# A change to a kernel

A Trainium2 kernel in raw Bass. Each change is traced through the code before it is run; then its result is given, and at the end why.

## The inputs

From the reference program:

~~~python
kernel_name = 'mk_seq_preln_d1_jaxref_r8_1b211a'
~~~

The reference program's inputs, by name, type and shape:

~~~text
L0_attn_out: float32 [8, 512, 128]
L0_attn_W_write: float32 [128, 128]
L0_attn_W_read: float32 [128, 128]
L0_attn_W_alpha: float32 [1, 128]
L0_attn_W_beta: float32 [1, 128]
L0_attn_A_log: float32 [1]
L0_attn_dt_bias: float32 [1]
L0_ffn_Wr: float32 [128, 8]
L0_ffn_br: float32 [8]
L0_ffn_W1: float32 [8, 128, 512]
L0_ffn_b1: float32 [8, 512]
L0_ffn_W2: float32 [8, 512, 128]
L0_ffn_b2: float32 [8, 128]
~~~

## The kernel

This version passes the check below. Parts that the changes do not touch are left out, as marked.

~~~python
from contextlib import ExitStack
import concourse.bass as bass
from concourse import mybir
P = 128
TILES = 4
LEVELS = 7
LN_EPS = 1e-5
TOP_P = 0.8
X_SCALE = 16.0
FAR = 1e30
RSQRT_SEED = float(0x5F3759DF)
ALU = mybir.AluOpType
ACT = mybir.ActivationFunctionType
AX_X = mybir.AxisListType.X
F32 = mybir.dt.float32
F16 = mybir.dt.float16
BF16 = mybir.dt.bfloat16
I32 = mybir.dt.int32
RMAX = bass.bass_isa.ReduceOp.max
def preln_layer(nc, x_in, W_write, W_read, W_alpha, W_beta, A_log, dt_bias, Wr, br, W1, b1, W2, b2, out):
    B, T, D = x_in.shape
    E, _, F = W1.shape
    N = T // P
    H = B // TILES
    G = N * B
    FB = F // P
# ... lines 27 to 31 left out
    with ctx:
        def sb(name, shape, dt=F32):
            return ctx.enter_context(nc.sbuf_tensor(name, shape, dt))
        def sem(name):
            return ctx.enter_context(nc.semaphore(name))
        x_all = sb("x_all", [P, N, B, D])
        rkT_all = sb("rkT_all", [P, B, 1 + T])
        w1f = sb("w1f", [P, E, F])
        w2f = sb("w2f", [P, E, FB, D])
        w1p = sb("w1p", [P, 2, E, F], F16)
# ... lines 42 to 60 left out
        after = sb("after", [P, P])
# ... lines 62 to 72 left out
        wmax = sb("wmax", [P, 8])
        wsq = sb("wsq", [P, 4])
        rk = [sb(f"rk{h}", [P, TILES, D]) for h in range(H)]
        wkx = [sb(f"wkx{h}", [P, TILES, P + 1]) for h in range(H)]
# ... lines 77 to 81 left out
        V = [sb(f"V{h}", [P, TILES, D]) for h in range(H)]
        LT = [sb(f"LT{h}", [P, TILES, P]) for h in range(H)]
        intraT = [sb(f"intraT{h}", [P, TILES, P]) for h in range(H)]
        X = [sb(f"X{h}", [P, TILES, P]) for h in range(H)]
        XT = [sb(f"XT{h}", [P, TILES, P]) for h in range(H)]
        Tn = [sb(f"Tn{h}", [P, TILES, P]) for h in range(H)]
        R = [sb(f"R{h}", [P, TILES, D]) for h in range(H)]
        vnew = [sb(f"vnew{h}", [P, TILES, D]) for h in range(H)]
        oT = [sb(f"oT{h}", [P, TILES, P]) for h in range(H)]
        S = [sb(f"S{h}", [P, TILES, D]) for h in range(H)]
        xn = rk
        xp = [sb(f"xp{h}", [P, 2, TILES, P], F16) for h in range(H)]
        w2words = w2f[:, :, :, :].rearrange("p e c d -> p (e c d)")
        squares = (w2p[:, :, :, :, :].rearrange("p a e c d -> p (a e c d)").bitcast(F32),
                   w1p[:, :, :, :].rearrange("p a e f -> p (a e f)").bitcast(F32))
        hf = [w2words[:, 512 * i:512 * (i + 1)] for i in range(2)]
        hp = [w1f[:, E // 2 * i:E // 2 * (i + 1), :].rearrange("p e f -> p (e f)").bitcast(F16).rearrange(
            "p (a c t) -> p a c t", a=2, c=FB) for i in range(2)]
        mst = sb("mst", [P, TILES, 6])
# ... lines 101 to 113 left out
        bank = [ctx.enter_context(nc.psum_tensor(f"bank{i}", [P, 512], F32)) for i in range(8)]
        tl = lambda b: bank[b][:, :].rearrange("p (t c) -> p t c", t=TILES)
        def gq(bk):
            return [bank[b][:, 0:2 * (P + 1)].rearrange("p (t c) -> p t c", t=2) for b in bk[1:3]]
        ATT = (0, 1, 2)
        ATT_FIRST = ((0, 1, 2), (4, 5, 6))
        PREP, UP, DOWN = 3, (4, 5), (6, 7)
        TURN = (3, 4)
        ZC = (3, 7)
        zc = lambda b, lo, hi: bank[ZC[b]][:, 2 * lo:2 * hi].rearrange("p (g c) -> p c g", c=2)
        sums = lambda b, k, lo, hi: bank[ZC[b]][:, 2 * G + k * (hi - lo):2 * G + (k + 1) * (hi - lo)]
        PART = ((0, B), (B, G))
        x_landed = [sem(f"x_landed{n}") for n in range(N)]
        small_landed = sem("small_landed")
        w1_landed, w2_landed = sem("w1_landed"), sem("w2_landed")
        ident_ready, tri_ready, consts = sem("ident_ready"), sem("tri_ready"), sem("consts")
        pool_link, dve_link, act_link = sem("pool_link"), sem("dve_link"), sem("act_link")
# ... lines 131 to 137 left out
        base_ready = sem("base_ready")
        scale_ready, w_squares, small_scaled = sem("scale_ready"), sem("w_squares"), sem("small_scaled")
        att = [{k: sem(f"att{h}_{k}") for k in
                ("wkx", "ldU", "wkT_ps", "wkt", "gq_ps", "B_ps", "expB", "D_ps", "dec", "rkd", "V_ps", "V", "WS_ps",
# ... lines 142 to 148 left out
        def done(n, h, per=1, k=0):
            return n * (H * per) + (h * per + k + 1)
        def nth(n, per=1, k=0):
            return n * per + (k + 1)
# ... lines 153 to 156 left out
        NSMALL = 10
        UNITS = E * FB
        DOWN_LAG, GATHER_LAG = FB + 1, 2 * FB + 1
        FIRST_ROUTER = ((7, 8), (9, 10, 11), (12, 13), (14, 15), (16, 17), (18, 19, 20, 21), (22, 23, 24, 25, 26))
        LATER = {7: (0,), 8: (1, 2), 9: (3, 4), **{s + 5: (s,) for s in range(5, 27)}}
        T_AT = [6 + 2 * k for k in range(1, LEVELS)]
        TURN_AT = [t + 2 for t in T_AT[:-1]]
        @block.sync
        def _(sp):
# ... lines 166 to 170 left out
            for n in range(1, N):
                sp.dma_start(x_all[:, n, :, :], x_v[n]).then_inc(x_landed[n], 16)
            sp.dma_start(w1f[:, :, :], W1.rearrange("e h f -> h e f")).then_inc(w1_landed, 16)
            for e in range(E):
                sp.dma_start(w2f[:, e, :, :], W2[e].rearrange("(c p) h -> p c h", p=P)).then_inc(w2_landed, 16)
            with sp.Fori(0, N) as n:
                for h in range(H):
# ... lines 178 to 182 left out
        def _(pool):
            count = [0]
            def link(ins):
                count[0] += 1
                ins.then_inc(pool_link, 1)
                pool.wait_ge(pool_link, count[0])
            link(pool.memset(ident[:, :], 0.0))
            pool.affine_select(out=ident[:, :], in_=ident[:, :], compare_op=ALU.not_equal, fill=1.0, base=0,
                               pattern=[[-1, P]], channel_multiplier=1).then_inc(ident_ready, 1)
            pool.memset(rkT_all[:, :, 0:1], 0.0).then_inc(zero_done, 1)
# ... lines 193 to 196 left out
            link(pool.memset(after[:, :], 1.0))
            pool.affine_select(out=upto[:, :], in_=upto[:, :], compare_op=ALU.is_ge, fill=0.0, base=0,
                               pattern=[[1, P]], channel_multiplier=-1)
            pool.affine_select(out=after[:, :], in_=after[:, :], compare_op=ALU.is_gt, fill=0.0, base=0,
                               pattern=[[-1, P]], channel_multiplier=1).then_inc(tri_ready, 1)
            pool.memset(ones_b[:, :], 1.0)
# ... lines 203 to 206 left out
            link(pool.memset(join[:, :, :], 0.0))
            pool.affine_select(out=ident_b[:, :], in_=ident_b[:, :], compare_op=ALU.not_equal, fill=1.0, base=0,
                               pattern=[[-1, P]], channel_multiplier=1)
            pool.affine_select(out=after_b[:, :], in_=after_b[:, :], compare_op=ALU.is_gt, fill=0.0, base=0,
                               pattern=[[-1, P]], channel_multiplier=1)
            pool.affine_select(out=far_b[:, :], in_=far_b[:, :], compare_op=ALU.is_gt, fill=-FAR, base=0,
                               pattern=[[1, P]], channel_multiplier=-1)
            pool.affine_select(out=ge_tri[:, :, :], in_=ge_tri[:, :, :], compare_op=ALU.is_ge, fill=0.0, base=0,
                               pattern=[[1, E], [-1, E]], channel_multiplier=0)
            v0 = join[:, 0, :].rearrange("p (c s) -> p c s", s=2)[:, :, 1]
            pool.affine_select(out=v0, in_=v0, compare_op=ALU.not_equal, fill=-1.0, base=0,
                               pattern=[[-2, P // 2]], channel_multiplier=1)
            for k in range(1, LEVELS):
                b = 1 << k
                v = join[:, k, :].rearrange("p (c s w) -> p c s w", s=2, w=b)[:, :, 0, :]
                link(pool.memset(v, -1.0))
                link(pool.affine_select(out=v, in_=v, compare_op=ALU.is_ge, fill=0.0, base=-b,
                                        pattern=[[-2 * b, P // (2 * b)], [0, b]], channel_multiplier=1))
                last = pool.affine_select(out=v, in_=v, compare_op=ALU.is_ge, fill=0.0, base=2 * b - 1,
                                          pattern=[[2 * b, P // (2 * b)], [0, b]], channel_multiplier=-1)
            last.then_inc(consts, 1)
            for h in range(H):
                pool.memset(S[h][:, :, :], 0.0).then_inc(zero_done, 1)
            def log_decays(n, h):
                for q in range(3):
                    ins = pool.tensor_tensor(ldU[h][:, q, :, :], upto[:, :].unsqueeze(1).to_broadcast([P, TILES, P]),
                                             bc(ldp[:, q, bass.ds(n * B + TILES * h, TILES)], P), ALU.mult)
                ins.then_inc(att[h]["ldU"], 1)
            def keys(n, h):
                a = att[h]
                pool.wait_ge(a["x1"], nth(n))
                pool.tensor_copy(wkx[h][:, :, :],
                                 rkT_all[:, TILES * h:TILES * h + TILES, bass.ds(n * P, P + 1)]).then_inc(a["wkx"], 1)
                log_decays(n, h)
            def decayed(n, h):
                pool.wait_ge(att[h]["expB"], nth(n))
                pool.tensor_tensor(rkd[h][:, :, :], wkx[h][:, :, 1:P + 1], expB[h][:, :, :],
                                   ALU.mult).then_inc(att[h]["rkd"], 1)
            def first_level(n, h):
                a = att[h]
                pool.wait_ge(a["LT"], nth(n))
                pool.tensor_tensor(Tn[h][:, :, :], LT[h][:, :, :],
                                   join[:, 0, :].unsqueeze(1).to_broadcast([P, TILES, P]), ALU.mult).then_inc(a["tmp0"], 1)
                pool.wait_ge(a["tmp0"], nth(n))
                pool.tensor_tensor(XT[h][:, :, :], Tn[h][:, :, :],
                                   ident[:, :].unsqueeze(1).to_broadcast([P, TILES, P]), ALU.add).then_inc(a["XT0"], 1)
# ... lines 253 to 259 left out
            KEYS_AFTER = E - 1
# ... lines 261 to 278 left out
        def _(act):
# ... lines 280 to 291 left out
            def keep_rkT(n, h):
                act.wait_ge(rkT_ps, done(n, h))
                src = tl(TURN[h] if n == 0 else TURN[0])
                if n == 0:
                    act.activation(wkx[h][:, :, 1:P + 1], src, ACT.Copy).then_inc(att[h]["wkx"], 1)
                first = P - 1 if n == 0 else 0
                act.activation(rkT_all[:, TILES * h:TILES * h + TILES, n * P + 1 + first:n * P + P + 1], src[:, :, first:P],
                               ACT.Copy).then_inc(rkT_sb, 1)
            def base(n, h, i):
                act.activation(xg(n, h)[:, i, :], xg(n, h)[:, i, :], ACT.Identity, scale=col(sc["one"], n, h, i),
                               bias=col(sc["nmr"], n, h, i)).then_inc(base_ready, 1)
            def gates_exp(p):
                lo, hi = PART[p]
                act.wait_ge(exp_in, 2 * p + 2)
                act.activation(s2["u"][:, :, lo:hi], s2["n"][:, :, lo:hi], ACT.Exp).then_inc(act_link, 1)
                act.activation(sc["num"][:, lo:hi], sc["mb"][:, lo:hi], ACT.Exp).then_inc(exp_out, 1)
                act.wait_ge(act_link, 2 + p)
                act.activation(sc["la"][:, lo:hi], s2["u"][:, 0, lo:hi], ACT.Ln, bias=1.0).then_inc(exp_out, 1)
            def decays_exp(p):
                lo, hi = PART[p]
                act.wait_ge(cum_ps, 3 * p + 3)
                for k, name in enumerate(("dexp", "ced", "tail")):
                    act.activation(sc[name][:, lo:hi], sums(p, k, lo, hi), ACT.Exp).then_inc(exp_out, 1)
            for h in range(H):
                keep_rkT(0, h)
            gates_exp(0)
            decays_exp(0)
            act.wait_ge(cols_ready, 1)
            def scaled(dst, bk, name, n, h):
                for i in range(TILES):
                    ins = act.activation(dst[h][:, i, :], tl(bk)[:, i, :], ACT.Copy, scale=col(sc[name], n, h, i))
                return ins
            def att_keys(n, h, bk):
                act.wait_ge(att[h]["wkT_ps"], nth(n))
                scaled(wkt, bk[0], "tail", n, h).then_inc(att[h]["wkt"], 1)
            def att_expB(n, h, bk):
                act.wait_ge(att[h]["B_ps"], nth(n))
                act.activation(expB[h][:, :, :], tl(bk[0]), ACT.Exp).then_inc(att[h]["expB"], 1)
            def att_dec(n, h, bk):
                act.wait_ge(att[h]["D_ps"], nth(n))
                act.activation(dec[h][:, :, :], tl(bk[0]), ACT.Exp).then_inc(att[h]["dec"], 1)
            def att_v(n, h, bk):
                act.wait_ge(att[h]["V_ps"], nth(n))
                scaled(V, bk[0], "nrm", n, h).then_inc(att[h]["V"], 1)
            def att_x0(n, h, bk):
                act.wait_ge(att[h]["X0_ps"], nth(n))
                act.activation(X[h][:, :, :], tl(bk[2]), ACT.Copy).then_inc(att[h]["X0"], 1)
            def att_xt(n, h, bk, k):
                act.wait_ge(att[h]["turn_ps"], nth(n, LEVELS - 2, k - 1))
                act.activation(XT[h][:, :, :], tl(bk[2]), ACT.Copy).then_inc(att[h]["XT"], 1)
            def att_vnew(n, h, bk):
                act.wait_ge(att[h]["VN_ps"], nth(n))
                scaled(vnew, bk[0], "beta", n, h).then_inc(att[h]["vnew"], 1)
            def att_oT(n, h, bk):
                act.wait_ge(att[h]["OT_ps"], nth(n))
                act.activation(oT[h][:, :, :], tl(bk[2]), ACT.Copy).then_inc(att[h]["oT"], 1)
            def weight_squares(k, w):
                half = E * F // 2
                for i in range(2):
                    act.activation(squares[k][:, i * half:(i + 1) * half], w[:, i * half:(i + 1) * half], ACT.Square,
                                   accum_out=wsq[:, 2 * k + i:2 * k + i + 1]).then_inc(w_squares, 1)
            def high_1(e):
                act.activation(w1p[:, 0, e, :], w1f[:, e, :], ACT.Copy, scale=wmax[:, 4:5]).then_inc(w1_hi, 1)
            def high_2(e):
                act.activation(w2p[:, 0, e, :, :], w2f[:, e, :, :], ACT.Copy, scale=wmax[:, 5:6]).then_inc(w2_hi, 1)
                act.activation(w2f[:, e, :, :], w2f[:, e, :, :], ACT.Copy, scale=wmax[:, 5:6]).then_inc(w2_hi, 1)
            BASE_AT = (9, 11, 13, 15)
            def att_at(u, n, h):
                bk = ATT
                if u == 0:
                    att_keys(n, h, bk)
                if u == 1:
                    att_expB(n, h, bk)
                if u == 3:
                    att_dec(n, h, bk)
                if u == 4:
                    att_v(n, h, bk)
                if u == 7:
                    att_x0(n, h, bk)
                if u in TURN_AT:
                    att_xt(n, h, bk, TURN_AT.index(u) + 1)
                if u in BASE_AT:
                    base(n, h, BASE_AT.index(u))
                if u == 20:
                    att_vnew(n, h, bk)
                if u == 21:
                    att_oT(n, h, bk)
            def prep_at(u, n, h):
                if u == 5:
                    act.wait_ge(m["xnT_ps"], done(n, h))
                    act.activation(xp[h][:, 0, :, :], tl(PREP), ACT.Copy, scale=X_SCALE).then_inc(m["xhi"], 1)
                if u == 10:
                    act.wait_ge(m["lg"], done(n, h))
                    act.activation(pe_[:, :, :], lg[:, :, :], ACT.Exp).then_inc(m["e"], 1)
                if u == 22:
                    act.wait_ge(m["gT_ps"], done(n, h))
                    act.activation(gT[h][:, :, :], bank[PREP][0:E, :].rearrange("p (t c) -> p t c", t=TILES),
                                   ACT.Copy).then_inc(m["gT"], 1)
            def slot(moe, prep, attn, before):
                n, h = moe
                for u in range(UNITS):
                    e, c = divmod(u, FB)
                    act.wait_ge(m["up_ps"], done(n, h, UNITS, u))
                    act.wait_ge(m["hlo"], done(n, h, UNITS, u))
                    act.activation(hf[u % 2], bank[UP[u % 2]][:, :], ACT.Relu, bias=b1s[:, e, c:c + 1]).then_inc(m["hf"], 1)
                    if c == 0:
                        act.wait_ge(m["dn_ps"], done(n, h, E, e))
                    act.activation(hp[e % 2][:, 0, c, :], bank[UP[u % 2]][:, :], ACT.Relu,
                                   bias=b1s[:, e, c:c + 1]).then_inc(m["hhi"], 1)
                    if attn:
                        att_at(u, *attn)
                    if before is None:
                        for stage in FIRST_ROUTER[u] if u < len(FIRST_ROUTER) else ():
                            prep_at(stage, *moe)
                    if prep:
                        for stage in (u,) if before else LATER.get(u, ()):
                            prep_at(stage, *prep)
            for stage in (att_keys, att_expB, att_dec, att_v):
                for h in range(H):
                    stage(0, h, ATT_FIRST[h])
            act.wait_ge(w1_landed, 16)
            att_x0(0, 0, ATT_FIRST[0])
            weight_squares(0, w1f[:, :, :].rearrange("p e f -> p (e f)"))
            att_x0(0, 1, ATT_FIRST[1])
            act.wait_ge(w2_landed, 16 * E)
            weight_squares(1, w2words)
            keep_rkT(1, 0)
            act.wait_ge(rk_made, H)
            for k in range(1, LEVELS - 1):
                for h in range(H):
                    att_xt(0, h, ATT_FIRST[h], k)
                if k == 1:
                    keep_rkT(1, 1)
                    keep_rkT(2, 0)
                    for i in range(TILES):
                        base(0, 0, i)
                if k == 2:
                    keep_rkT(2, 1)
                    keep_rkT(3, 0)
                    act.wait_ge(scale_ready, 3)
                    act.wait_ge(w_squares, 4)
                    high_1(0)
                    high_1(1)
                if k == 3:
                    keep_rkT(3, 1)
                    high_1(2)
                    high_2(0)
                    high_1(3)
                if k == 4:
                    gates_exp(1)
                    high_2(1)
                    high_1(4)
                    high_2(2)
                if k == 5:
                    decays_exp(1)
                    high_1(5)
            att_vnew(0, 0, ATT_FIRST[0])
            high_1(6)
            high_2(3)
            high_1(7)
            att_oT(0, 0, ATT_FIRST[0])
            high_2(4)
            for i in range(TILES):
                base(0, 1, i)
            att_vnew(0, 1, ATT_FIRST[1])
            high_2(5)
            att_oT(0, 1, ATT_FIRST[1])
            high_2(6)
            prep_at(5, 0, 0)
            high_2(7)
            act.nop().then_inc(m["hhi"], 2)
            act.wait_ge(w1_lo, E)
            act.wait_ge(w2_lo, 2)
            act.wait_ge(cols_ready, 2)
            slot((0, 0), (0, 1), (1, 0), None)
            with act.Fori(0, N - 2) as n:
                slot((n, 1), (n + 1, 0), (n + 1, 1), (n, 0))
                slot((n + 1, 0), (n + 1, 1), (n + 2, 0), (n, 1))
            slot((N - 2, 1), (N - 1, 0), (N - 1, 1), (N - 2, 0))
            slot((N - 1, 0), (N - 1, 1), None, (N - 2, 1))
            slot((N - 1, 1), None, None, (N - 1, 0))
        @block.vector
        def _(dve):
            count = [0]
            def link(ins):
                count[0] += 1
                ins.then_inc(dve_link, 1)
                dve.wait_ge(dve_link, count[0])
            def rsqrt(x, y, q, link):
                link(dve.tensor_scalar(y.bitcast(I32), x.bitcast(I32), -0.5, RSQRT_SEED, ALU.mult, ALU.add))
                for _ in range(3):
                    link(dve.scalar_tensor_tensor(q, y, -0.5, y, ALU.mult, ALU.mult))
                    link(dve.tensor_tensor(q, q, x, ALU.mult))
                    link(dve.scalar_tensor_tensor(y, q, 1.5, y, ALU.add, ALU.mult))
            def statistics(n):
                dve.wait_ge(x_landed[n], 16)
                for b in range(B):
                    dve.bn_stats(stats[:, n * B + b, :], x_all[:, n, b, :]).then_inc(stats_done, 1)
            def moments(p):
                dve.wait_ge(stats_done, PART[p][1])
                for g in range(*PART[p]):
                    last = dve.bn_aggr(mv[:, g, :], stats[:, g, :])
                link(last)
            def norms(p):
                lo, hi = PART[p]
                mean, var = mv[:, lo:hi, 0], mv[:, lo:hi, 1]
                dve.tensor_scalar(s2["v"][:, 0, lo:hi], var, LN_EPS, None, ALU.add)
                link(dve.tensor_scalar(s2["v"][:, 1, lo:hi], var, float(D), 1e-30, ALU.mult, ALU.max))
                rsqrt(s2["v"][:, :, lo:hi], s2["r"][:, :, lo:hi], s2["q"][:, :, lo:hi], link)
                rstd, rn = s2["r"][:, 0, lo:hi], s2["r"][:, 1, lo:hi]
                link(dve.scalar_tensor_tensor(sc["f"][:, lo:hi], rstd, 1e12, rn, ALU.mult, ALU.min))
                dve.tensor_scalar(sc["one"][:, lo:hi], rstd, 1.0, None, ALU.add)
                dve.scalar_tensor_tensor(sc["nmr"][:, lo:hi], mean, -1.0, rstd, ALU.mult, ALU.mult)
            def read_keys(n, h):
                if n > 0:
                    dve.wait_ge(rkT_ps, done(n - 1, h))
                for i in range(TILES):
                    g = n * B + TILES * h + i
                    ins = dve.tensor_scalar(rk[h][:, i, :], x_all[:, n, TILES * h + i, :], mv[:, g, 0:1],
                                            sc["f"][:, g:g + 1], ALU.subtract, ALU.mult)
                ins.then_inc(rk_made, 1)
            def lengths(p):
                lo, hi = PART[p]
                s = sc["nrm"][:, lo:hi]
                link(dve.tensor_tensor(s, s2["v"][:, 1, lo:hi], s2["r"][:, 1, lo:hi], ALU.mult))
                link(dve.tensor_tensor(s, s, s2["r"][:, 0, lo:hi], ALU.mult))
                link(dve.tensor_scalar(s, s, 1e-12, None, ALU.max))
            def gates_in(p):
                lo, hi = PART[p]
                z, na = s2["z"][:, :, lo:hi], s2["n"][:, :, lo:hi]
                dve.wait_ge(z_ps, PART[p][1] // TILES)
                link(dve.tensor_tensor(z, zc(p, lo, hi), sc["nrm"][:, lo:hi].unsqueeze(1).to_broadcast([P, 2, hi - lo]), ALU.mult))
                dve.wait_ge(small_landed, 16 * NSMALL)
                link(dve.tensor_scalar(s2["z"][:, 0, lo:hi], s2["z"][:, 0, lo:hi], dtb[:, :], None, ALU.add))
                dve.scalar_tensor_tensor(na, z, -1.0, z, ALU.mult, ALU.min).then_inc(exp_in, 1)
                dve.tensor_scalar(sc["mb"][:, lo:hi], s2["z"][:, 1, lo:hi], 0.0, None, ALU.min).then_inc(exp_in, 1)
# ... lines 528 to 545 left out
            def decays_out(p):
                lo, hi = PART[p]
                dve.wait_ge(exp_out, 5 * p + 5)
                dve.tensor_scalar(sc["ndexp"][:, lo:hi], sc["dexp"][:, lo:hi], -1.0, None, ALU.mult).then_inc(cols_ready, 1)
            def weight_bounds():
                dve.wait_ge(w_squares, 4)
                dve.tensor_reduce(wmax[:, 0:2], wsq[:, :].rearrange("p (w i) -> p w i", w=2), AX_X, ALU.max)
                dve.wait_ge(b1T_sb, 1)
                for k, t in ((2, wrf[:, :]), (3, b1s[:, :, :].rearrange("p e c -> p (e c)"))):
                    last = dve.tensor_reduce(wmax[:, k:k + 1], t, AX_X, ALU.max, apply_absolute_value=True)
                last.then_inc(scale_ready, 1)
            def weight_scales():
                dve.wait_ge(scale_ready, 2)
                link(dve.tensor_scalar(wmax[:, 4:8], wmax[:, 4:8], 1e-30, None, ALU.max))
                link(dve.tensor_scalar(wmax[:, 4:6].bitcast(I32), wmax[:, 4:6].bitcast(I32), 0.5, float(0x3F800000 // 2),
                                       ALU.mult, ALU.add))
                link(dve.scalar_tensor_tensor(wmax[:, 4:5], wmax[:, 4:5], float(P), wmax[:, 7:8], ALU.mult, ALU.add))
                link(dve.tensor_scalar(wmax[:, 4:7].bitcast(I32), wmax[:, 4:7].bitcast(I32), 0x7F800000, None, ALU.bitwise_and))
                link(dve.reciprocal(wmax[:, 4:7], wmax[:, 4:7]))
                link(dve.tensor_scalar(wmax[:, 4:5], wmax[:, 4:5], 2.0 ** 14 / X_SCALE, None, ALU.mult))
                link(dve.tensor_scalar(wmax[:, 5:7], wmax[:, 5:7], 2.0 ** 12, None, ALU.mult))
                dve.nop().then_inc(scale_ready, 1)
            def weight_small():
                b1c = b1s[:, :, :].rearrange("p e c -> p (e c)")
                dve.tensor_scalar(wmax[:, 0:1], wmax[:, 6:7], X_SCALE, None, ALU.mult)
                link(dve.scalar_tensor_tensor(wmax[:, 1:2], wmax[:, 4:5], X_SCALE, wmax[:, 5:6], ALU.mult, ALU.mult))
                link(dve.reciprocal(wmax[:, 0:2], wmax[:, 0:2]))
                dve.tensor_scalar(b1c, b1c, wmax[:, 4:5], X_SCALE, ALU.mult, ALU.mult).then_inc(small_scaled, 1)
                link(dve.tensor_scalar(wrp[:, 0, :], wrf[:, :], wmax[:, 6:7], None, ALU.mult))
                dve.scalar_tensor_tensor(wrp[:, 1, :], wrf[:, :], wmax[:, 6:7], wrp[:, 0, :], ALU.mult,
                                         ALU.subtract).then_inc(small_scaled, 1)
            def att_products(n, h, bk):
                a = att[h]
                dve.wait_ge(a["gq_ps"], nth(n))
                dve.wait_ge(a["dec"], nth(n))
                for i in range(TILES):
                    ins = dve.scalar_tensor_tensor(LT[h][:, i, :], gq(bk)[i // 2][:, i % 2, 0:P], col(sc["beta"], n, h, i),
                                                   dec[h][:, i, :], ALU.mult, ALU.mult)
                ins.then_inc(a["LT"], 1)
                for c in range(2):
                    ins = dve.tensor_tensor(intraT[h][:, 2 * c:2 * c + 2, :], gq(bk)[c][:, :, 1:P + 1],
                                            dec[h][:, 2 * c:2 * c + 2, :], ALU.mult)
                ins.then_inc(a["intra"], 1)
            def att_r(n, h, bk):
                a = att[h]
                dve.wait_ge(a["WS_ps"], nth(n))
                dve.wait_ge(a["V"], nth(n))
                for i in range(TILES):
                    ins = dve.scalar_tensor_tensor(R[h][:, i, :], tl(bk[1])[:, i, :], col(sc["ndexp"], n, h, i),
                                                   V[h][:, i, :], ALU.mult, ALU.add)
                ins.then_inc(a["R"], 1)
            def att_tn(n, h, bk, k):
                a = att[h]
                dve.wait_ge(a["T_ps"], nth(n, LEVELS - 1, k - 1))
                dve.tensor_tensor(Tn[h][:, :, :], tl(bk[0]), join[:, k, :].unsqueeze(1).to_broadcast([P, TILES, P]),
                                  ALU.mult).then_inc(a["Tn"], 1)
            def att_x(n, h, bk, k):
                a = att[h]
                if k < LEVELS - 1:
                    dve.wait_ge(a["XC_ps"], nth(n, LEVELS - 2, k - 1))
                    dve.tensor_tensor(X[h][:, :, :], tl(bk[1]), X[h][:, :, :], ALU.add).then_inc(a["X"], 1)
                else:
                    dve.wait_ge(a["last_ps"], nth(n))
                    dve.tensor_tensor(XT[h][:, :, :], tl(bk[1]), XT[h][:, :, :], ALU.add).then_inc(a["A"], 1)
            def att_s(n, h, bk):
                a = att[h]
                dve.wait_ge(a["SN_ps"], nth(n))
                dve.wait_ge(a["OT_ps"], nth(n))
                for i in range(TILES):
                    ins = dve.scalar_tensor_tensor(S[h][:, i, :], S[h][:, i, :], col(sc["ced"], n, h, i),
                                                   tl(bk[1])[:, i, :], ALU.mult, ALU.add)
                ins.then_inc(a["S"], 1)
            def att_x1(n, h, bk):
                dve.wait_ge(att[h]["O_ps"], nth(n))
                dve.wait_ge(base_ready, done(n, h, TILES, TILES - 1))
                dve.tensor_tensor(xg(n, h), tl(bk[0]), xg(n, h), ALU.add).then_inc(att[h]["x1"], 1)
            def split_low(e):
                dve.wait_ge(w1_hi, e + 1)
                dve.scalar_tensor_tensor(w1p[:, 1, e, :], w1f[:, e, :], wmax[:, 4:5], w1p[:, 0, e, :], ALU.mult,
                                         ALU.subtract).then_inc(w1_lo, 1)
            def att_at(u, n, h):
# ... lines 627 to 639 left out
            LINKS = 40
# ... lines 641 to 648 left out
                def mlink(ins):
                    cnt[0] += 1
                    ins.then_inc(m["link"], 1)
                def prior():
                    dve.wait_ge(m["link"], n * (H * LINKS) + (h * LINKS + cnt[0]))
# ... lines 654 to 746 left out
            def gather(group, e, i):
                n, h = group
                if i == 0:
                    dve.wait_ge(m["dn_ps"], 2 + done(n, h, E, e))
                    if e == 0:
                        dve.wait_ge(m["acc0"], done(n, h))
                    else:
                        dve.wait_ge(m["acc"], 2 + done(n, h, E, e - 1))
                ins = dve.scalar_tensor_tensor(xg(n, h)[:, i, :], tl(DOWN[e % 2])[:, i, :], gates[h][:, i, e:e + 1],
                                               xg(n, h)[:, i, :], ALU.mult, ALU.add)
                if i == TILES - 1:
                    ins.then_inc(m["acc"], 1)
            def slot(moe, prep, attn, before):
                n, h = moe
                for u in range(UNITS):
                    e, c = divmod(u, FB)
                    if u >= GATHER_LAG:
                        gather(moe, *divmod(u - GATHER_LAG, TILES))
                    elif before:
                        gather(before, *divmod(UNITS + u - GATHER_LAG, TILES))
                    if attn:
                        att_at(u, *attn)
                    dve.wait_ge(m["hf"], done(n, h, UNITS, u))
                    dve.wait_ge(m["hhi"], 2 + done(n, h, UNITS, u))
                    dve.tensor_tensor(hp[e % 2][:, 1, c, :], hf[u % 2], hp[e % 2][:, 0, c, :],
                                      ALU.subtract).then_inc(m["hlo"], 1)
                    if before is None:
                        for stage in FIRST_ROUTER[u] if u < len(FIRST_ROUTER) else ():
                            prep_at(stage, *moe)
                    if prep:
                        for stage in (u,) if before else LATER.get(u, ()):
                            prep_at(stage, *prep)
            for h in range(H):
                dve.nop().then_inc(att[h]["x1"], 1)
            statistics(0)
            moments(0)
            norms(0)
            for h in range(H):
                read_keys(0, h)
            lengths(0)
            statistics(1)
            gates_in(0)
            statistics(2)
            gates_out(0)
            dve.wait_ge(tri_ready, 1)
            for q in range(3):
                ins = dve.tensor_tensor(ldU[0][:, q, :, :], upto[:, :].unsqueeze(1).to_broadcast([P, TILES, P]),
                                        bc(ldp[:, q, 0:TILES], P), ALU.mult)
            ins.then_inc(att[0]["ldU"], 1)
            decays_out(0)
            statistics(3)
            moments(1)
            norms(1)
            dve.wait_ge(zero_done, 1 + H + H)
            for h in range(H):
                dve.nop().then_inc(att[h]["S"], 1)
            def between(k, part):
                if k <= 3:
                    read_keys(k, part)
                if (k, part) == (1, 1):
                    weight_bounds()
                if (k, part) == (2, 0):
                    weight_scales()
                if (k, part) == (2, 1):
                    weight_small()
                if (k, part) == (4, 0):
                    lengths(1)
                if (k, part) == (4, 1):
                    gates_in(1)
                if (k, part) == (5, 1):
                    gates_out(1)
                if k >= 4:
                    split_low(2 * (k - 4) + part)
            att_products(0, 0, ATT_FIRST[0])
            dve.wait_ge(att[0]["LT"], 1)
            dve.wait_ge(consts, 1)
            dve.tensor_tensor(Tn[0][:, :, :], LT[0][:, :, :], join[:, 0, :].unsqueeze(1).to_broadcast([P, TILES, P]),
                              ALU.mult).then_inc(att[0]["tmp0"], 1)
            dve.wait_ge(att[0]["tmp0"], 1)
            dve.tensor_tensor(XT[0][:, :, :], Tn[0][:, :, :], ident[:, :].unsqueeze(1).to_broadcast([P, TILES, P]),
                              ALU.add).then_inc(att[0]["XT0"], 1)
            att_products(0, 1, ATT_FIRST[1])
            for h in range(H):
                att_r(0, h, ATT_FIRST[h])
            for k in range(1, LEVELS):
                for h in range(H):
                    att_tn(0, h, ATT_FIRST[h], k)
                between(k, 0)
                for h in range(H):
                    att_x(0, h, ATT_FIRST[h], k)
                between(k, 1)
            att_s(0, 0, ATT_FIRST[0])
            decays_out(1)
            att_x1(0, 0, ATT_FIRST[0])
            split_low(6)
            for u in range(4):
                prep_at(u, 0, 0)
            att_s(0, 1, ATT_FIRST[1])
            prep_at(4, 0, 0)
            att_x1(0, 1, ATT_FIRST[1])
            split_low(7)
            prep_at(6, 0, 0)
            dve.nop().then_inc(m["hlo"], 2)
            dve.nop().then_inc(m["acc"], 2)
            slot((0, 0), (0, 1), (1, 0), None)
            with dve.Fori(0, N - 2) as n:
                slot((n, 1), (n + 1, 0), (n + 1, 1), (n, 0))
                slot((n + 1, 0), (n + 1, 1), (n + 2, 0), (n, 1))
            slot((N - 2, 1), (N - 1, 0), (N - 1, 1), (N - 2, 0))
            slot((N - 1, 0), (N - 1, 1), None, (N - 2, 1))
            slot((N - 1, 1), None, None, (N - 1, 0))
            for q in range(UNITS - GATHER_LAG, UNITS):
                gather((N - 1, 1), *divmod(q, TILES))
        @block.tensor
        def _(pe):
            def turn_rk(n, h):
                pe.wait_ge(rk_made, done(n, h))
                if n > 0:
                    pe.wait_ge(rkT_sb, n * H + h)
                for i in range(TILES):
                    ins = pe.transpose(tl(TURN[h] if n == 0 else TURN[0])[:, i, :], rk[h][:, i, :], ident[:, :])
                ins.then_inc(rkT_ps, 1)
            def alpha_beta(n, h):
                pe.wait_ge(rkT_sb, done(n, h))
                for i in range(TILES):
                    g = n * B + TILES * h + i
                    keys = rkT_all[:, TILES * h + i, n * P + 1:n * P + P + 1] if n else wkx[h][:, i, 1:P + 1]
                    ins = pe.matmul(bank[ZC[min(n, 1)]][:, 2 * g:2 * g + 2], keys, wab[:, :], start=True, stop=True)
                ins.then_inc(z_ps, 1)
            def decay_sums(p):
                lo, hi = PART[p]
                pe.wait_ge(ld_ready, 3 * p + 1)
                for k, t in enumerate((upto, ones, after)):
                    pe.matmul(sums(p, k, lo, hi), t[:, :], sc["ld"][:, lo:hi], start=True, stop=True).then_inc(cum_ps, 1)
# ... lines 881 to 890 left out
            pe.wait_ge(zero_done, 1 + H)
            def att_keys(n, h, bk):
                a = att[h]
                pe.wait_ge(a["x1"], nth(n))
                pe.wait_ge(a["wkx"], nth(n))
                for i in range(TILES):
                    ins = pe.transpose(tl(bk[0])[:, i, :], wkx[h][:, i, 0:P], ident[:, :])
                ins.then_inc(a["wkT_ps"], 1)
            def att_b(n, h, bk):
                a = att[h]
                pe.wait_ge(a["ldU"], nth(n))
                pe.wait_ge(a["wkt"], nth(n))
                for q in range(3):
                    ins = pe.matmul(bank[bk[0]][:, :], ones_b[:, :], ldU[h][:, q, :, :].rearrange("p t c -> p (t c)"),
                                    start=(q == 0), stop=(q == 2))
                ins.then_inc(a["B_ps"], 1)
            def att_gq(n, h, bk):
                for i in range(TILES):
                    ins = pe.matmul(gq(bk)[i // 2][:, i % 2, :], wkx[h][:, i, 0:P], wkx[h][:, i, :], start=True, stop=True)
                ins.then_inc(att[h]["gq_ps"], 1)
            def att_d(n, h, bk):
                a = att[h]
                pe.wait_ge(a["expB"], nth(n))
                for q in range(3):
                    pe.matmul(bank[bk[0]][:, :], after_b[:, :], ldU[h][:, q, :, :].rearrange("p t c -> p (t c)"),
                              start=(q == 0), stop=False)
                pe.matmul(bank[bk[0]][:, :], ident_b[:, :], far_b[:, :].unsqueeze(1).to_broadcast([P, TILES, P]),
                          start=False, stop=True).then_inc(a["D_ps"], 1)
            def att_v(n, h, bk):
                a = att[h]
                pe.wait_ge(a["dec"], nth(n))
                for i in range(TILES):
                    ins = pe.matmul(tl(bk[0])[:, i, :], wkx[h][:, i, 1:P + 1], WwT[:, :], start=True, stop=True)
                ins.then_inc(a["V_ps"], 1)
            def att_ws(n, h, bk):
                a = att[h]
                pe.wait_ge(a["intra"], nth(n))
                pe.wait_ge(a["S"], nth(n))
                for i in range(TILES):
                    ins = pe.matmul(tl(bk[1])[:, i, :], wkx[h][:, i, 0:P], S[h][:, i, :], start=True, stop=True)
                ins.then_inc(a["WS_ps"], 1)
            def att_x0(n, h, bk):
                a = att[h]
                pe.wait_ge(a["XT0"], nth(n))
                for i in range(TILES):
                    ins = pe.transpose(tl(bk[2])[:, i, :], XT[h][:, i, :], ident[:, :])
                ins.then_inc(a["X0_ps"], 1)
            def att_t(n, h, bk, k):
                a = att[h]
                if k == 1:
                    pe.wait_ge(a["X0"], nth(n))
                    pe.wait_ge(a["V"], nth(n))
                else:
                    pe.wait_ge(a["X"], nth(n, LEVELS - 2, k - 2))
                for i in range(TILES):
                    ins = pe.matmul(tl(bk[0])[:, i, :], LT[h][:, i, :], X[h][:, i, :], start=True, stop=True)
                ins.then_inc(a["T_ps"], 1)
            def att_turn(n, h, bk, k):
                for i in range(TILES):
                    ins = pe.transpose(tl(bk[2])[:, i, :], X[h][:, i, :], ident[:, :])
                ins.then_inc(att[h]["turn_ps"], 1)
            def att_xc(n, h, bk, k):
                a = att[h]
                pe.wait_ge(a["Tn"], nth(n, LEVELS - 1, k - 1))
                if k == 1:
                    pe.wait_ge(a["R"], nth(n))
                else:
                    pe.wait_ge(a["XT"], nth(n, LEVELS - 2, k - 2))
                for i in range(TILES):
                    if k < LEVELS - 1:
                        ins = pe.matmul(tl(bk[1])[:, i, :], XT[h][:, i, :], Tn[h][:, i, :], start=True, stop=True)
                    else:
                        ins = pe.matmul(tl(bk[1])[:, i, :], Tn[h][:, i, :], XT[h][:, i, :], start=True, stop=True)
                ins.then_inc(a["XC_ps"] if k < LEVELS - 1 else a["last_ps"], 1)
            def att_vn(n, h, bk):
                a = att[h]
                pe.wait_ge(a["A"], nth(n))
                for i in range(TILES):
                    ins = pe.matmul(tl(bk[0])[:, i, :], XT[h][:, i, :], R[h][:, i, :], start=True, stop=True)
                ins.then_inc(a["VN_ps"], 1)
            def att_so(n, h, bk):
                a = att[h]
                pe.wait_ge(a["vnew"], nth(n))
                pe.wait_ge(a["rkd"], nth(n))
                for i in range(TILES):
                    ins = pe.matmul(tl(bk[1])[:, i, :], wkt[h][:, i, :], vnew[h][:, i, :], start=True, stop=True)
                ins.then_inc(a["SN_ps"], 1)
                for i in range(TILES):
                    pe.matmul(tl(bk[2])[:, i, :], S[h][:, i, :], rkd[h][:, i, :], start=True, stop=False)
                    ins = pe.matmul(tl(bk[2])[:, i, :], vnew[h][:, i, :], intraT[h][:, i, :], start=False, stop=True)
                ins.then_inc(a["OT_ps"], 1)
            def att_o(n, h, bk):
                a = att[h]
                pe.wait_ge(a["oT"], nth(n))
                for i in range(TILES):
                    ins = pe.matmul(tl(bk[0])[:, i, :], oT[h][:, i, :], WoT[:, :], start=True, stop=True)
                ins.then_inc(a["O_ps"], 1)
            def att_at(u, n, h):
                bk = ATT
                for at, stage in ((0, att_keys), (1, att_b), (2, att_gq), (3, att_d), (4, att_v), (5, att_ws), (7, att_x0),
                                  (20, att_vn), (21, att_so), (23, att_o)):
                    if u == at:
                        stage(n, h, bk)
                if u in T_AT:
                    att_t(n, h, bk, T_AT.index(u) + 1)
                if u in TURN_AT:
                    att_turn(n, h, bk, TURN_AT.index(u) + 1)
                if u - 1 in T_AT:
                    att_xc(n, h, bk, T_AT.index(u - 1) + 1)
            def prep_at(u, n, h):
                if u == 5:
                    pe.wait_ge(m["xn"], done(n, h))
                    for i in range(TILES):
                        ins = pe.transpose(tl(PREP)[:, i, :], xn[h][:, i, :], ident[:, :])
                    ins.then_inc(m["xnT_ps"], 1)
                if u == 7:
                    pe.wait_ge(m["xlo"], done(n, h))
                    for i in range(TILES):
                        for a in range(2):
                            ins = pe.matmul(bank[PREP][:, 2 * E * i:2 * E * i + 2 * E], xp[h][:, a, i, :],
                                            wrp[:, :, :].rearrange("p w e -> p (w e)"), start=(a == 0), stop=(a == 1))
                    ins.then_inc(m["lg_ps"], 1)
                if u == 22:
                    pe.wait_ge(m["gate"], done(n, h))
                    for i in range(TILES):
                        ins = pe.transpose(bank[PREP][0:E, i * P:(i + 1) * P], gate[h][:, i, :], ident[:, :])
                    ins.then_inc(m["gT_ps"], 1)
                if u == 24:
                    pe.wait_ge(m["gT"], done(n, h))
                    for i in range(TILES):
                        ins = pe.matmul(tl(PREP)[:, i, :], gT[h][:, i, :], b2_sb[:, :], start=True, stop=True)
                    ins.then_inc(m["b2_ps"], 1)
            def down(group, e, i):
                n, h = group
                if i == 0:
                    pe.wait_ge(m["hlo"], 2 + done(n, h, UNITS, e * FB + FB - 1))
                    pe.wait_ge(m["acc"], done(n, h, E, e))
                for c in range(FB):
                    for j, (a, w) in enumerate(((0, 0), (0, 1), (1, 0))):
                        ins = pe.matmul(tl(DOWN[e % 2])[:, i, :], hp[e % 2][:, a, c, i * P:(i + 1) * P],
                                        w2p[:, w, e, c, :], start=(c == 0 and j == 0),
                                        stop=(c == FB - 1 and j == 2))
                if i == TILES - 1:
                    ins.then_inc(m["dn_ps"], 1)
            def slot(moe, prep, attn, before):
                n, h = moe
                def up(u):
                    e, c = divmod(u, FB)
                    pe.wait_ge(m["hhi"], done(n, h, UNITS, u))
                    for j, (a, w) in enumerate(((0, 0), (1, 0), (0, 1))):
                        ins = pe.matmul(bank[UP[u % 2]][:, :], w1p[:, w, e, c * P:(c + 1) * P],
                                        xp[h][:, a, :, :].rearrange("p t c -> p (t c)"), start=(j == 0), stop=(j == 2))
                    ins.then_inc(m["up_ps"], 1)
                for u in range(UNITS):
# ... lines 1045 to 1054 left out
                    if before is None:
                        for stage in FIRST_ROUTER[u] if u < len(FIRST_ROUTER) else ():
                            prep_at(stage, *moe)
                    if prep:
                        for stage in (u,) if before else LATER.get(u, ()):
                            prep_at(stage, *prep)
            for stage in (att_keys, att_gq):
                for h in range(H):
                    stage(0, h, ATT_FIRST[h])
            decay_sums(0)
            pe.wait_ge(consts, 1)
            pe.wait_ge(cols_ready, 1)
            for stage in (att_b, att_d, att_v, att_ws, att_x0):
                for h in range(H):
                    stage(0, h, ATT_FIRST[h])
            def between(k, part):
                if (k, part) == (1, 1):
                    turn_rk(1, 0)
                if (k, part) == (2, 0):
                    alpha_beta(1, 0)
                    turn_rk(1, 1)
                if (k, part) == (2, 1):
                    alpha_beta(1, 1)
                    turn_rk(2, 0)
                if (k, part) == (3, 0):
                    alpha_beta(2, 0)
                    turn_rk(2, 1)
                if (k, part) == (3, 1):
                    alpha_beta(2, 1)
                    turn_rk(3, 0)
                if (k, part) == (4, 0):
                    alpha_beta(3, 0)
                    turn_rk(3, 1)
                if (k, part) == (4, 1):
                    alpha_beta(3, 1)
                if (k, part) == (6, 0):
                    decay_sums(1)
            for k in range(1, LEVELS):
                for h in range(H):
                    att_t(0, h, ATT_FIRST[h], k)
                    if k > 1:
                        att_turn(0, h, ATT_FIRST[h], k - 1)
                between(k, 0)
                for h in range(H):
                    att_xc(0, h, ATT_FIRST[h], k)
                between(k, 1)
            for h in range(H):
                for stage in (att_vn, att_so, att_o):
                    stage(0, h, ATT_FIRST[h])
            pe.wait_ge(small_scaled, 2)
            prep_at(5, 0, 0)
# ... lines 1106 to 1120 left out
_INS = ['L0_attn_out', 'L0_attn_W_write', 'L0_attn_W_read', 'L0_attn_W_alpha', 'L0_attn_W_beta', 'L0_attn_A_log',
        'L0_attn_dt_bias', 'L0_ffn_Wr', 'L0_ffn_br', 'L0_ffn_W1', 'L0_ffn_b1', 'L0_ffn_W2', 'L0_ffn_b2']
def kernel(**inputs):
# ... lines 1124 to 1129 left out
    for name in _INS:
        a = _np.ascontiguousarray(inputs[name])
        arrays[f"in_{name}_dram"] = a
        args.append(nc.dram_tensor(f"in_{name}_dram", a.shape, _mybir.dt.from_np(a.dtype), kind="ExternalInput").ap())
    x = inputs['L0_attn_out']
    args.append(nc.dram_tensor("out_0_dram", x.shape, _mybir.dt.float32, kind="ExternalOutput").ap())
# ... lines 1136 to 1139 left out
~~~

## The check

Each version is built for the chip and then run in the instruction-level simulator with its race detector on. The run must end, and the outputs must be finite and agree with the reference within bounds. A version can fail by a data race, a semaphore race, a deadlock, NaN or inf, wrong values, a read of memory that it has not written, or a refusal by the build. The simulator fills memory that was never written with NaN and refuses most reads of bytes that still belong to an earlier tile.

## Change 1, to the kernel above

~~~diff
--- before.py
+++ after.py
@@ -345,11 +345,12 @@
             def att_oT(n, h, bk):
                 act.wait_ge(att[h]["OT_ps"], nth(n))
                 act.activation(oT[h][:, :, :], tl(bk[2]), ACT.Copy).then_inc(att[h]["oT"], 1)
-            def weight_squares(k, w):
-                half = E * F // 2
-                for i in range(2):
-                    act.activation(squares[k][:, i * half:(i + 1) * half], w[:, i * half:(i + 1) * half], ACT.Square,
-                                   accum_out=wsq[:, 2 * k + i:2 * k + i + 1]).then_inc(w_squares, 1)
+            def weight_squares(k, i):
+                half = slice(i * E * F // 2, (i + 1) * E * F // 2)
+                w = w2words if k else w1f[:, :, :].rearrange("p e f -> p (e f)")
+                act.wait_ge(w2_landed if k else w1_landed, 16 * (E if k else 1))
+                act.activation(squares[k][:, half], w[:, half], ACT.Square,
+                               accum_out=wsq[:, 2 * k + i:2 * k + i + 1]).then_inc(w_squares, 1)
             def high_1(e):
                 act.activation(w1p[:, 0, e, :], w1f[:, e, :], ACT.Copy, scale=wmax[:, 4:5]).then_inc(w1_hi, 1)
             def high_2(e):
@@ -406,15 +407,18 @@
                     if prep:
                         for stage in (u,) if before else LATER.get(u, ()):
                             prep_at(stage, *prep)
-            for stage in (att_keys, att_expB, att_dec, att_v):
+            for stage in (att_keys, att_expB):
                 for h in range(H):
                     stage(0, h, ATT_FIRST[h])
-            act.wait_ge(w1_landed, 16)
+            att_dec(0, 0, ATT_FIRST[0])
+            weight_squares(0, 0)
+            att_dec(0, 1, ATT_FIRST[1])
+            att_v(0, 0, ATT_FIRST[0])
             att_x0(0, 0, ATT_FIRST[0])
-            weight_squares(0, w1f[:, :, :].rearrange("p e f -> p (e f)"))
+            att_v(0, 1, ATT_FIRST[1])
             att_x0(0, 1, ATT_FIRST[1])
-            act.wait_ge(w2_landed, 16 * E)
-            weight_squares(1, w2words)
+            weight_squares(0, 1)
+            weight_squares(1, 0)
             keep_rkT(1, 0)
             act.wait_ge(rk_made, H)
             for k in range(1, LEVELS - 1):
@@ -423,8 +427,7 @@
                 if k == 1:
                     keep_rkT(1, 1)
                     keep_rkT(2, 0)
-                    for i in range(TILES):
-                        base(0, 0, i)
+                    weight_squares(1, 1)
                 if k == 2:
                     keep_rkT(2, 1)
                     keep_rkT(3, 0)
@@ -450,6 +453,8 @@
             high_2(3)
             high_1(7)
             att_oT(0, 0, ATT_FIRST[0])
+            for i in range(TILES):
+                base(0, 0, i)
             high_2(4)
             for i in range(TILES):
                 base(0, 1, i)
@@ -805,9 +810,9 @@
                     read_keys(k, part)
                 if (k, part) == (1, 1):
                     weight_bounds()
-                if (k, part) == (2, 0):
+                if (k, part) == (2, 1):
                     weight_scales()
-                if (k, part) == (2, 1):
+                if (k, part) == (3, 0):
                     weight_small()
                 if (k, part) == (4, 0):
                     lengths(1)
~~~

### Trace

1. The diff, hunk by hunk.
   - Hunk 1: `weight_squares(k, i)` now does one half per call, with its own wait on `w1_landed` (16) or `w2_landed` (16·E). It still writes `squares[k]` and one `wsq` column, and increments `w_squares`.
   - Hunk 2: the Activation prologue interleaves `att_dec`, `weight_squares(0, 0)`, `att_v` and `att_x0`. `weight_squares(0, 1)` and `(1, 0)` precede `keep_rkT(1, 0)`.
   - Hunk 3: in the `k == 1` block, `base(0, 0, i)` leaves and `weight_squares(1, 1)` enters, after `keep_rkT(2, 0)`.
   - Hunk 4: `base(0, 0, i)` reappears after `att_oT(0, 0, ...)`.
   - Hunk 5: on Vector, `weight_scales` moves from (2, 0) to (2, 1), and `weight_small` from (2, 1) to (3, 0). `weight_bounds` stays at (1, 1).

2. Hunk 1: are the halves and the waits right? `half = slice(i * E * F // 2, (i + 1) * E * F // 2)` gives [0, EF/2) for i = 0 and [EF/2, EF) for i = 1, as before. The `wsq` columns are 0, 1, 2, 3 over the four calls, which matches `sb("wsq", [P, 4])`. The waits are 16 for `w1f` (one DMA) and 16·E for `w2f` (E DMAs), both the full counts. The Trainium skill says only the full count means that the data has landed, and the full counts are used. All operands are SBUF ones for ScalarE, so the form is legal.

3. Hunk 2: can the new prologue order block? B/TILES gives H, and the two-entry `ATT_FIRST` fits H = 2. Tensor runs its stages over both heads: `att_b, att_d, att_v, att_ws, att_x0`.
   - Activation `att_dec(0, 0)` needs `D_ps` of head 0. Tensor `att_d(0, 0)` waits `expB` of head 0, already issued.
   - `weight_squares(0, 0)` needs only the W1 load, issued by sync with no dependence on Activation shown.
   - `att_v(0, 0)` needs Tensor's `att_v(0, 0)`, which waits `dec` of head 0.
   - `att_x0(0, 0)` needs Tensor's `att_x0(0, 0)`, which stands behind `att_ws(0, 1)`. That waits `intra` of head 1, from `att_products(0, 1)`, which waits `dec` of head 1. `att_dec(0, 1)` is earlier on Activation, so this is satisfied.
   - Vector reaches `att_products(0, 1)` before its first wait on `V` in `att_r`, so the later `att_v(0, 1)` does not hold it.
   
   The prologue closes without a cycle.

4. Hunk 2 and banks: does Tensor overwrite bank 4 before the later `att_v(0, 1)` reads it? `att_t(0, 1, ..., 1)` has `pe.wait_ge(a["V"], nth(n))`, which closes it.

5. Hunk 3: `squares[1]` lies over `w1p`. Could `high_1(0)` write `w1p` while the last square is still being written? The `k == 2` block has `act.wait_ge(w_squares, 4)` in front of `high_1(0)`, so the fourth square has completed. Vector's `split_low` waits for `w1_hi`. No overlap here.

6. Hunk 3, the count: where does the fourth increment of `w_squares` now sit? The calls in Activation order are (0, 0) → 1, (0, 1) → 2, (1, 0) → 3, and (1, 1) → 4. The fourth follows, in the `k == 1` block, both `att_xt` calls with k = 1, `keep_rkT(1, 1)` and `keep_rkT(2, 0)`. Before the change all four came ahead of the loop. The question is whether a consumer of the value 4 is needed for Activation to get that far.

7. The consumer is Vector. `between(1, 1)` runs `read_keys(1, 1)`, then `weight_bounds()`, whose first line is `dve.wait_ge(w_squares, 4)`. Vector issues in its own order, so nothing after this wait goes on until 4 is reached. The next work after it is `att_tn(0, 0, ..., 2)` and `att_tn(0, 1, ..., 2)`.

8. What Activation needs first. `keep_rkT(n, h)` begins with `act.wait_ge(rkT_ps, done(n, h))`.
   - `keep_rkT(1, 0)`: done = 1·2 + 0 + 1 = 3.
   - `keep_rkT(1, 1)`: done = 4.
   - `keep_rkT(2, 0)`: done = 2·2 + 0 + 1 = 5.
   
   `rkT_ps` rises by one per `turn_rk`. The two turns of n = 0 are not printed; the printed calls for these counts are (1, 0) in Tensor `between(1, 1)`, (1, 1) in `between(2, 0)`, and (2, 0) in `between(2, 1)`. So 3 and 4 arrive early, and 5 arrives only with `turn_rk(2, 0)`.

9. Can Tensor reach `between(2, 1)`? In trip k = 2 it does:
   - `att_t(0, h, ..., 2)`, which waits `X` = 1. Vector's `att_x` at k = 1 came before `between(1, 1)`, so this is met.
   - `att_turn` at level 1.
   - `between(2, 0)`: `alpha_beta(1, 0)` waits `rkT_sb` ≥ 3, met by `keep_rkT(1, 0)`. `turn_rk(1, 1)` waits `rk_made` ≥ 4, met by `read_keys(1, 1)`, and `rkT_sb` ≥ 1·2 + 1 = 3. `rkT_ps` becomes 4.
   - `att_xc(0, 0, ..., 2)`: `pe.wait_ge(a["Tn"], nth(n, LEVELS - 1, k - 1))`, that is `Tn` ≥ 2.
   
   The second `Tn` increment is Vector's `att_tn` with k = 2, which stands behind `weight_bounds`. Tensor stops here, before `between(2, 1)`.

10. The cycle in full:
    - Vector: waits `w_squares` ≥ 4, at 3.
    - Activation: waits `rkT_ps` ≥ 5 in `keep_rkT(2, 0)`, at 4, with `weight_squares(1, 1)` behind it.
    - Tensor: waits `Tn` ≥ 2 of head 0, at 1, with `turn_rk(2, 0)` behind it.
    
    Could another engine break it? `Tn` as a semaphore is incremented in Vector's `att_tn`. The pool's `first_level` increments `tmp0` and `XT0`, not `Tn`. Every printed increment of `w_squares` is in `weight_squares`. `turn_rk(2, 0)` also needs `rk_made` ≥ 5, from `read_keys(2, 0)` in Vector's `between(2, 0)`, again behind the same wait. The loop closes a second way.

11. Was this cycle present before? Then 4 was reached before the loop, so Vector passed `weight_bounds` and produced `Tn` = 2. Tensor went on to `turn_rk(2, 0)`, and `keep_rkT(2, 0)` merely held Activation for a while. The only new element is the square placed behind that wait.

12. Hunk 4, briefly: `base(0, 0, i)` precedes `base(0, 1, i)`, so `base_ready` still counts 4 then 8. `att_x1(0, 0)` waits 4, which follows `att_oT(0, 0)`, whose inputs do not need that `att_x1`. Nothing there.

13. Hunk 5, briefly: Activation's `act.wait_ge(scale_ready, 3)` at `k == 2` follows `keep_rkT(3, 0)`, needing `rkT_ps` = 7 from Tensor's `between(3, 1)`. That needs `Tn` and `XT` of earlier levels and `read_keys(3, 0)`, at which point Vector has already passed `weight_scales` in (2, 1). No second cycle. `weight_small` at (3, 0) still precedes Tensor's `small_scaled` wait after the loop.

14. Weighing: the halves, load waits, buffer overlays and base counts hold. The three-engine cycle of step 10 does not depend on timing, since each wait's only supplier stands behind the next engine's wait. The unprinted lines are not needed for it. The forecast is a hang in the k = 1 to k = 2 stretch of the prologue, before any output is complete.

Verdict before the run: it deadlocks (chance of passing: 3 in 100).

### Result

The version deadlocked.

~~~text
DeadlockException: Deadlock detected!
simulate(): machine quiescent with 35 timeline(s) still parked — deadlock:
  core 0 I-188: parked on SemWait { wait: SyncWait { sync_type: semaphore, id: 129, ant_name: Some("scale_ready"), wait_mode: sem_ge_imm, wait_value: Some(1), wait_reg: None }, receive_overhead_ns: 35 }
  core 0 I-2089: parked on SemWait { wait: SyncWait { sync_type: semaphore, id: 130, ant_name: Some("w_squares"), wait_mode: sem_ge_imm, wait_value: Some(4), wait_reg: None }, receive_overhead_ns: 7 }
[cut]
~~~

## Trying a fix

Step 10 names this cycle. `w_squares` ≥ 4 at I-2089 is Vector's wait in `weight_bounds`; `scale_ready` ≥ 1 at I-188 is likely the left-out consumer behind it. The message is cut. The fourth square must precede `keep_rkT(2, 0)`; after `keep_rkT(1, 1)` suffices.

~~~diff
--- before.py
+++ after.py
@@ -427,6 +427,6 @@
                 if k == 1:
                     keep_rkT(1, 1)
+                    weight_squares(1, 1)
                     keep_rkT(2, 0)
-                    weight_squares(1, 1)
                 if k == 2:
                     keep_rkT(2, 1)
~~~

`keep_rkT(1, 1)` needs `rkT_ps` ≥ 4, whose `turn_rk(1, 1)` uses `read_keys(1, 1)`, ahead of `weight_bounds`. The square can then raise `w_squares` to 4 and release `Tn` and `turn_rk(2, 0)`. Counts and buffers stay as they were, and `high_1(0)` still follows all four squares. The remaining risk is a second fault among the moved scales, bases or left-out Pool lines that the deadlock hid; the printed waits show none. Chance of passing: 90 in 100.

The patched version passed the check.

The run confirms that the circle is gone and that no second fault hid behind it; the patched version was not run on a chip. The swap cures the fault and keeps the square in the `k == 1` block. It gives up only that square's place behind `keep_rkT(2, 0)`, which now waits behind the square. "The fourth square must precede `keep_rkT(2, 0)`" is too strong: by the printed lines, Vector's wait in `weight_bounds` could instead move behind `read_keys(2, 0)`. That `scale_ready` is downstream stays a guess at left-out lines.

## Why change 1 failed

The deciding rule comes from the code: a wait can never be met when its only supplier stands, through the other engines' program order, behind that same wait. Before the change, `weight_squares(1, w2words)` finished the count ahead of Activation's loop, so the `keep_rkT(2, 0)` wait did not stand before it. The Trainium skill's page "Debugging Trainium Hangs" lists unsatisfiable semaphore waits as a cause of hangs, so a chip would hang too (not run).

The trace in hindsight. The forecast of a deadlock was right, and steps 7 to 10 decided it; their counts hold on recount. The result shows the parked `w_squares` wait; the other two edges of the circle rest on the code, since the printed part of the message does not show them. Step 8 left two `turn_rk` calls of n = 0 to unprinted lines, and the `keep_rkT(0, h)` calls need those same counts. Step 13's claim of no second cycle fits the patched version, which keeps `weight_scales` at (2, 1) and passes.

To carry over. When a producer is moved later in one engine's program, list the waits now ahead of it and follow each one's supplier through the other engines; if any wait's only supplier stands behind the wait that this producer satisfies, the program hangs.
